# A change to a kernel

A Trainium2 kernel in raw Bass. Each change is traced through the code before it is run; then its result is given, and at the end why.

## The inputs

The reference program's inputs, by name, type and shape:

~~~text
x: float32 [4, 1024, 256]
ctx_1024: float32 [4, 77, 256]
mask_Bx1xSxS2_ff0: float32 [4, 1, 1024, 77]
L0_xattn_ln1_g: float32 [256]
L0_xattn_ln1_b: float32 [256]
L0_xattn_ln2_g: float32 [256]
L0_xattn_ln2_b: float32 [256]
L0_xattn_ln3_g: float32 [256]
L0_xattn_ln3_b: float32 [256]
L0_xattn_a1_wq: float32 [256, 256]
L0_xattn_a1_wk: float32 [256, 256]
L0_xattn_a1_wv: float32 [256, 256]
L0_xattn_a1_wo: float32 [256, 256]
L0_xattn_a1_bo: float32 [256]
L0_xattn_a2_wq: float32 [256, 256]
L0_xattn_a2_wk: float32 [256, 256]
L0_xattn_a2_wv: float32 [256, 256]
L0_xattn_a2_wo: float32 [256, 256]
L0_xattn_a2_bo: float32 [256]
L0_xattn_ff_w1: float32 [256, 2048]
L0_xattn_ff_b1: float32 [2048]
L0_xattn_ff_w2: float32 [1024, 256]
L0_xattn_ff_b2: float32 [256]
L0_xattn_d_q1: float32 [1]
L0_xattn_d_k1: float32 [1]
L0_xattn_d_v1: float32 [1]
L0_xattn_d_w1: float32 [1]
L0_xattn_d_q2: float32 [1]
L0_xattn_d_k2: float32 [1]
L0_xattn_d_v2: float32 [1]
L0_xattn_d_w2: float32 [1]
L1_xattn_ln1_w: float32 [256]
L1_xattn_ln2_w: float32 [256]
L1_xattn_Wq: float32 [256, 1024]
L1_xattn_Wk: float32 [256, 256]
L1_xattn_Wv: float32 [256, 256]
L1_xattn_Wo: float32 [1024, 256]
L1_xattn_Wgate: float32 [256, 1024]
L1_xattn_Wup: float32 [256, 1024]
L1_xattn_Wdown: float32 [1024, 256]
~~~

## The kernel

This version passes the check below. Parts that the changes do not touch are left out, as marked.

~~~python
from contextlib import ExitStack
import concourse.bass as bass
from concourse import mybir
F32 = mybir.dt.float32
BF16 = mybir.dt.bfloat16
I8 = mybir.dt.int8
I16 = mybir.dt.int16
F16 = mybir.dt.float16
U8 = mybir.dt.uint8
ALU = mybir.AluOpType
ACT = mybir.ActivationFunctionType
AX = mybir.AxisListType
B, S, D, M = 4, 1024, 256, 77
T = B * S
H = 16
DH = 16
HD, KV = 64, 4
P = 128
DC = D // P
CH = 256
NT = CH // P
U = T // CH
PARTS = S // CH
LEAD = PARTS
FF = 1024
FC = FF // P
HP = 80
HALF = 8 * HP
KT = S // P
ROWT = H * NT
AHEAD = 2
LAG = 5
SLOTS = 4
QW = 4 * M
BM = B * M
EXP_TANH_SET = 0
LN_EPS, RMS_EPS = 1e-5, 1e-6
PRE_ITEMS = [("tr", "A", 0.6, 0, None), ("q", "A", 1.9, 1.2, "tr"), ("k", "A", 1.9, 0, "tr"), ("v", "A", 1.9, 0, "tr")]
LOW_ITEMS = (
# ... lines 40 to 43 left out
HIGH_ITEMS = (
# ... lines 45 to 51 left out
BEHIND = {("high", "down"): ("low", "g", 0.1)}
ITEMS = {"pre": PRE_ITEMS, "low": LOW_ITEMS, "high": HIGH_ITEMS}
STARTS = {"pre": 2.0, "low": 2.0 * LAG + 3.5, "high": 0.5}
BANKS = 3
US_PER_HALF = 1.85
PAIR_GAP = 2.0
def item(items, name, n=0):
    return [i for i, x in enumerate(items) if x[0] == name][n]
def places(end):
    lo, hi = 0.1, 4.0
    for _ in range(30):
# ... lines 63 to 65 left out
        def ready(c):
# ... lines 67 to 69 left out
            if after:
                at_best = at[c][max(j for j in range(i) if ITEMS[c][j][0] == after)][1] + gap
            if name == "sc2" and i % 2 == item(LOW_ITEMS, "sc2") % 2 and ITEMS[c][i - 1][0] == "sc2":
                at_best = at[c][i - 1][1] + PAIR_GAP
            if (c, name) in BEHIND:
                other, group, gap = BEHIND[c, name]
                last = max(j for j, x in enumerate(ITEMS[other]) if x[0] == group)
                at_best = max(at_best, at[other][last][1] + gap if len(at[other]) > last else float("inf"))
            return max(at_best, at[c][-1][1] if i else 0.0, free[len(order) % BANKS])
        while any(len(at[c]) < len(ITEMS[c]) for c in ITEMS):
            able = {c: max(t, ready(c)) for c in ITEMS if len(at[c]) < len(ITEMS[c])}
            soon = min(able.values())
            left = lambda c: sum(x[2] for x in ITEMS[c][len(at[c]):])
            c = max((c for c in able if able[c] <= soon + 0.1), key=left)
            i = len(at[c])
            stop = able[c] + ITEMS[c][i][2] / US_PER_HALF * rate
# ... lines 86 to 91 left out
AT, ORDER = places(2 * ROWT - 1.5)
def banks(chains):
    out, last = {}, {}
    for k, (c, i) in enumerate(ORDER):
        if c in chains:
            out[c, i] = (k % BANKS, last.get(k % BANKS))
            last[k % BANKS] = (c, i)
    return out
def emptied(chain, engine, i):
    return sum(x[1] == engine for x in ITEMS[chain][:i + 1])
class Beside:
    def __init__(self, *parts):
        self.parts = [[float("-inf"), part] for part in parts]
    def until(self, half):
        while self.parts:
            part = min(self.parts, key=lambda x: x[0])
            if part[0] > half:
                break
            part[0] = next(part[1], None)
            if part[0] is None:
                self.parts.remove(part)
    def rest(self):
        self.until(float("inf"))
class Count:
    def __init__(self, sem, per, taken):
        self.sem, self.per, self.taken = sem, per, taken
    def wait(self, eng, u, k):
        eng.wait_ge(self.sem, u * self.per + (self.per + k))
        if eng.engine in (mybir.EngineType.Pool, mybir.EngineType.SP):
            self.plain(eng)
    def plain(self, eng):
        eng.sem_inc(self.taken, 1)
def xattn_pair(nc, a, out):
    ctx = ExitStack()
    with ctx:
        def sb(name, shape, dt):
            return ctx.enter_context(nc.sbuf_tensor(name, shape, dt))
        def pb(name, shape, dt):
            return ctx.enter_context(nc.psum_tensor(name, shape, dt))
        def sem(name):
            return ctx.enter_context(nc.semaphore(name))
        taken = sem("taken")
        counts = []
        def count(name, per):
            counts.append(Count(sem(name), per, taken))
            return counts[-1]
        def dram(name, shape, dt):
            return nc.dram_tensor(name, shape, dt, kind="Internal").ap()
        q_dram = dram("q_dram", (B, H, 32, S), BF16)
        k_dram = dram("k_dram", (B, H, 32, S), BF16)
        v_dram = dram("v_dram", (T, D), F16)
        k2_dram = dram("k2_dram", (B, P, 4 * QW), BF16)
        v2_dram = dram("v2_dram", (B, H * HP, P), BF16)
        k1_dram = dram("k1_dram", (B, P, 2 * KV * 2 * M), F32)
        vw_dram = dram("vw_dram", (B, H * HP, D), F32)
        def weight(name, rows, cols):
            return sb(name + "_sb", [P, rows // P, cols], F32)
        wq, wk, wv, wo = (weight("a1_w" + x, D, D) for x in "qkvo")
        wq2, wo2 = weight("a2_wq", D, D), weight("a2_wo", D, D)
        w1, w2 = weight("ff_w1", D, 2 * FF), weight("ff_w2", FF, D)
        Wq = weight("Wq", D, H * HD)
        Wgate, Wup, Wdown = weight("Wgate", D, FF), weight("Wup", D, FF), weight("Wdown", FF, D)
        ident = sb("ident", [P, P], F32)
        identb = sb("identb", [P, P], BF16)
        cols = sb("cols", [P, 8, DC], F32)
        b1c = sb("b1c", [P, 2 * FC], F32)
        rows = sb("rows", [P, 3, D], F32)
        raw = sb("raw", [P, 8], F32)
        inv = sb("inv", [P, 8], F32)
        der = sb("der", [P, 8], F32)
        DQ1, DK1, DV1, DW1, DQ2, DK2, DV2, DW2 = range(8)
        AL1, OSC1, AL2, OSC2 = range(4)
        minus1 = sb("minus1", [P, 1], F32)
        eps_half = sb("eps_half", [P, B], F32)
        QM = sb("QM", [P, 4, CH], BF16)
        KC = sb("KC", [P, 4, S], BF16)
        VB = sb("VB", [P, KT, D], F16)
        negmax = sb("negmax", [P, ROWT], F32)
        ebias = sb("ebias", [P, ROWT], F32)
        rowsum = sb("rowsum", [P, ROWT], F32)
        rowden = sb("rowden", [P, ROWT], F32)
        rowinv = sb("rowinv", [P, ROWT], F32)
        E = sb("E", [P, 2, S], F32)
        Pn = sb("Pn", [P, 2, S], I16)
        PT = sb("PT", [P, SLOTS, KT, CH], I16)
        OS = sb("OS", [P, CH], F32)
        oT = sb("oT", [P, DC, CH], F32)
        xa = sb("xa", [P, NT, D], F32)
        haT = sb("haT", [P, DC, CH], F32)
        sta = sb("sta", [P, NT, 6], F32)
        mva = sb("mva", [P, NT, 2], F32)
        rsa = sb("rsa", [P, NT], F32)
        q8 = sb("q8", [P, 2, 2 * CH], I8)
        qkb = sb("qkb", [P, 2, 2, CH], BF16)
        vh = sb("vh", [P, NT, D], F16)
        xs = sb("xs", [P, 2, NT, D], F32)
        xns = sb("xns", [P, 2, NT, D], F32)
        hTs = sb("hTs", [P, 2, DC, CH], F32)
        hids = sb("hids", [P, 2, FC, CH], F32)
        pps = sb("pps", [P, 2, NT, HALF], F32)
        pTs = sb("pTs", [P, 2, 5, CH], F32)
        scs = sb("scs", [P, 2, 3, 8, M], F32)
        st = sb("st", [P, B, 6], F32)
        mv = sb("mv", [P, B, 2], F32)
        va = sb("va", [P, B], F32)
        rs = sb("rs", [P, B], F32)
        nmx = sb("nmx", [P, 2, 3, 8], F32)
        lsum = sb("lsum", [P, 2, 3, 8], F32)
        rsum = sb("rsum", [P, 2, 3, 8], F32)
        o2T = sb("o2T", [P, DC, CH], F32)
        q28 = sb("q28", [P, 2, CH], I8)
# ... lines 203 to 210 left out
        VW = sb("VW", [P, 10, D], F32)
# ... lines 212 to 219 left out
        qc, qs = hid1[:, 0:4, :], hid1[:, 4:8, :]
        rowps = [pb(f"rowps{i}", [P, S], F32) for i in range(2)]
        outps = pb("outps", [P, CH * 2], F32)
        work = [pb(f"work{i}", [P, 2 * CH], F32) for i in range(BANKS)]
# ... lines 224 to 231 left out
        VWS = 4
# ... lines 233 to 249 left out
        v1T = z32[0:HD, 0:KV * BM].rearrange("p (g n) -> p g n", g=KV)
        weights_in = sem("weights_in")
        zeroed = sem("zeroed")
        scratch_zero = sem("scratch_zero")
        setup_dve = sem("setup_dve")
        setup_link = sem("setup_link")
        setup_emptied = sem("setup_emptied")
        setup_pool = sem("setup_pool")
        setup_act = sem("setup_act")
        setup_filled = sem("setup_filled")
        setup_ready = sem("setup_ready")
        setup_placed = sem("setup_placed")
        vw_stored = [sem(f"vw{i}_stored") for i in range(VWS)]
        basics_in = sem("basics_in")
        small_in = sem("small_in")
        context_in = sem("context_in")
        context_zero = sem("context_zero")
        basics_ready = sem("basics_ready")
        pads = sem("pads")
        xa_in = count("xa_in", 16)
        a_bn = count("a_bn", 1)
        a_stats = count("a_stats", 1)
        a_rstd = count("a_rstd", 3)
        a_normed = count("a_normed", 1)
        a_filled = count("a_filled", len(PRE_ITEMS))
        a_emptied = count("a_emptied", len(PRE_ITEMS))
        a_bf16 = count("a_bf16", 3)
        qk_out = count("qk_out", 64)
        v_out = count("v_out", 16)
        k_in = [count(f"k{i}_in", 16) for i in range(4)]
        q_in = [count(f"q{i}_in", 64) for i in range(4)]
        v_in = [count(f"vb{i}_in", 16) for i in range(4)]
        row_filled = count("row_filled", ROWT)
        row_max = count("row_max", ROWT)
        row_bias = count("row_bias", ROWT)
        row_exp = count("row_exp", ROWT)
        row_den = count("row_den", ROWT)
        row_inv = count("row_inv", ROWT)
        row_round = count("row_round", ROWT)
        turned_in = [count(f"turned{i}_in", 16 * H) for i in range(2)]
        probs_used = count("probs_used", H)
        o_ready = count("o_ready", 4)
        o_out = [count(f"o{i}_out", 64) for i in range(4)]
        x_in = count("x_in", 16)
        low_tables = count("low_tables", 32)
        l_filled = count("l_filled", len(LOW_ITEMS))
        l_act = count("l_act", emptied("low", "A", 999))
        l_dve = count("l_dve", emptied("low", "D", 999))
        l_stats = count("l_stats", 2)
        l_rstd = count("l_rstd", 4)
        l_normed = count("l_normed", 2)
        l_biased = count("l_biased", 3)
        q2_ready = count("q2_ready", 1)
        LOW_LINKS = 14
        l_link = count("l_link", LOW_LINKS)
        l_diff = count("l_diff", 4)
        l_exp = count("l_exp", 4)
        rounded = count("rounded", 4)
        l_probs = count("l_probs", 4)
        gelu_ready = count("gelu_ready", 2)
        rope_in = count("rope_in", 32)
        k1_in = count("table1_in", 16)
        mask_in = count("mask_in", 16)
        vw_in = count("vw_in", 32)
        h_filled = count("h_filled", len(HIGH_ITEMS))
        h_act = count("h_act", emptied("high", "A", 999))
        h_dve = count("h_dve", emptied("high", "D", 999))
# ... lines 317 to 319 left out
        HIGH_LINKS = 6
# ... lines 321 to 333 left out
        BASIC_LOADS = 3 + 1
        SMALL_LOADS = 8 + 8
        CONTEXT_LOADS = 4 + 5
        OTHER_LOADS = 9 + 3 + 1
        BASIC_ZEROS = 8
        VW_ITEMS = B * H // 2
        SETUP_ITEMS = 18 + VW_ITEMS
        setup_at = lambda n: 4 + n
        def later(part):
            for half in part:
                yield half + setup_at(SETUP_ITEMS) + 2
        STEP = {"pre": False, "attn": False, "old": False, "low": False, "high": False, "more": False, "setup": False}
        def all_steps(eng, step, before_attention=lambda: None, before_last=lambda: None):
            def loop(first, last, **parts):
                parts = {**STEP, **parts}
                if last - first == 1:
                    step(first, parts)
                    return
                with eng.Fori(0, last - first) as i:
                    step(i + first, parts)
            loop(-LEAD, 0, pre=True)
            before_attention()
            loop(0, 1, pre=True, attn=True, more=True, setup=True)
            loop(1, 2, pre=True, attn=True, more=True, old=True, low=True)
            loop(2, U - LEAD, pre=True, attn=True, more=True, old=True, low=True, high=True)
            before_last()
            loop(U - LEAD, U - 1, attn=True, more=True, old=True, low=True, high=True)
            loop(U - 1, U, attn=True, old=True, low=True, high=True)
            loop(U, U + 1, old=True, low=True, high=True)
            loop(U + 1, U + 2, high=True)
        def side(parts, eng, v, pre=None, low=None, high=None, setup=None):
            runs = [c for c in ITEMS if parts[c]]
            if parts["setup"]:
                return Beside(setup(), later(pre(eng, v + LEAD, runs)))
            return Beside(*[f(eng, v + d, runs) for c, d, f in (("pre", LEAD, pre), ("low", -1, low), ("high", -2, high))
                            if parts[c] and f])
        def tiles(parts, n):
            return parts["old"] if n < 0 else parts["attn"] if n < ROWT else parts["attn"] and parts["more"]
        def pre_load(sp, unit, u):
            a_normed.wait(sp, u, 0)
            a_filled.wait(sp, u, 1 - len(PRE_ITEMS))
            sp.dma_start(xa[:], a["x"].rearrange("b s n -> (b s) n")[tok(unit * CH, CH), :]
                         .rearrange("(t p) n -> p t n", p=P)).then_inc(xa_in.sem, 16)
# ... lines 377 to 389 left out
        def queries(sp, v, h):
            unit = v if h < H else v + 1
            row_filled.wait(sp, v, NT * (h - 3))
            h = h % H
            sp.dma_start(QM[32 * (h % 4):32 * (h % 4) + 32, h % 4, :],
                         q_dram[bass.ds(unit // PARTS, 1), h:h + 1, :, bass.ds(unit % PARTS * CH, CH)]
                         .rearrange("b h r n -> (b h) r n")).then_inc(q_in[h % 4].sem, 16)
        def keys(sp, unit, quad):
            sp.dma_start(KC[:, quad, :], k_dram[bass.ds(unit // PARTS, 1), 4 * quad:4 * quad + 4]
                         .rearrange("b h r n -> (b h) r n")).then_inc(k_in[quad].sem, 16)
        def values_in(sp, unit, quad):
            sp.dma_start(VB[:, :, quad * 4 * DH:(quad + 1) * 4 * DH],
                         v_dram[tok(unit // PARTS * S, S), quad * 4 * DH:(quad + 1) * 4 * DH]
                         .rearrange("(t p) n -> p t n", p=P)).then_inc(v_in[quad].sem, 16)
        def attn_sync(sp, v, parts, beside):
            def output(quad):
                o_ready.wait(sp, v, quad + 1)
                if quad == 0:
                    l_filled.wait(sp, v - 1, 1)
                for j in range(4):
                    h = (4 * quad + j) % H
                    sp.dma_start(oT[DH * (h % 8):DH * (h % 8) + DH, h // 8, :], OS[32 * j:32 * j + DH, :]
                                 ).then_inc(o_out[j].sem, 16)
            def turn(n):
                g, e = n // 2, n % 2
                row_round.wait(sp, v, n + 1)
                if e == 0:
                    probs_used.wait(sp, v, g - SLOTS + 1)
                sp.dma_start_transpose(PT[:, g % SLOTS, :, e * P:(e + 1) * P].bitcast(BF16), Pn[:, e, :].bitcast(BF16)
                                       ).then_inc(turned_in[e].sem, 16)
# ... lines 420 to 479 left out
        def _(sp):
            for c in counts:
                sp.sem_inc(c.sem, c.per)
            def load(loads, arrived):
                for dst, src in loads:
                    sp.dma_start(dst, src, allow_slow_non_contiguous=dst.shape[-1] <= 2 * FC and src.ndim == 2
                                 ).then_inc(arrived, 16)
# ... lines 487 to 550 left out
            def step(v, parts):
                beside = side(parts, sp, v, pre_sync, low_sync, high_sync, setup_sync)
                if parts["attn"] or parts["old"]:
                    attn_sync(sp, v, parts, beside)
                beside.rest()
            def before_attention():
                sp.wait_ge(scratch_zero, 16 * BASIC_ZEROS)
                qk_out.wait(sp, LEAD - 1, qk_out.per)
                v_out.wait(sp, LEAD - 1, v_out.per)
                for h in range(3):
                    queries(sp, 0, h)
                for quad in range(4):
                    keys(sp, 0, quad)
                for quad in range(3):
                    values_in(sp, 0, quad)
            load(context_loads, context_in)
            all_steps(sp, step, before_attention)
            xa_in.wait(sp, U, 16)
            y_out.wait(sp, U - 1, 16)
        def pre_pool(pool, u, runs):
            yield 1.5
            a_stats.wait(pool, u, 1)
            nc.gpsimd.tensor_scalar(rsa[:], mva[:, :, 1], LN_EPS, 1.0, ALU.add, ALU.mult).then_inc(a_rstd.sem, 1)
            a_rstd.wait(pool, u, 1)
            nc.gpsimd.tensor_tensor(rsa[:], rsa[:], eps_half[:, 0:NT], ALU.pow).then_inc(a_rstd.sem, 2)
            for i, dst in ((1, qkb[:, 0].rearrange("p m n -> p (m n)")), (2, qkb[:, 1].rearrange("p m n -> p (m n)")),
                           (3, vh[:].rearrange("p t n -> p (t n)"))):
                yield AT["pre"][i][2] + 0.6
                if i == 1:
                    qk_out.wait(pool, u, 0)
                    v_out.wait(pool, u, 0)
                a_emptied.wait(pool, u, 1 + i)
                nc.gpsimd.tensor_copy(dst, q8[:, i % 2, :]).then_inc(a_bf16.sem, 1)
        def attn_pool(pool, v, parts, beside):
            def bias(n):
                row_max.wait(pool, v, n + 1)
                n = n % ROWT
                nc.gpsimd.tensor_tensor(ebias[:, n:n + 1], negmax[:, n:n + 1], der[:, AL1:AL1 + 1], ALU.mult
                                        ).then_inc(row_bias.sem, 1)
            def inverse(n):
                row_exp.wait(pool, v, n + 1)
                nc.gpsimd.tensor_tensor(rowden[:, n:n + 1], rowsum[:, n:n + 1], raw[:, DW1:DW1 + 1], ALU.mult
                                        ).then_inc(row_den.sem, 1)
                row_den.wait(pool, v, n + 1)
                nc.gpsimd.tensor_tensor(rowinv[:, n:n + 1], rowden[:, n:n + 1], minus1[:], ALU.pow
                                        ).then_inc(row_inv.sem, 1)
            if not parts["old"]:
                for n in range(AHEAD):
                    bias(n)
            for n in range(ROWT):
                if parts["attn"]:
                    inverse(n)
                beside.until(2 * n)
                if tiles(parts, n + AHEAD):
                    bias(n + AHEAD)
                beside.until(2 * n + 1)
        def norm_scale(pool, u, layer, mv, va, rs, stats, rstd, n, rms):
            stats.wait(pool, u, n + 1)
            step = (4 if rms else 2) * n
            if rms:
                nc.gpsimd.tensor_tensor(va, mv[:, :, 0], mv[:, :, 0], ALU.mult).then_inc(rstd.sem, 1)
                rstd.wait(pool, u, step + 1)
                nc.gpsimd.tensor_tensor(va, va, mv[:, :, 1], ALU.add).then_inc(rstd.sem, 1)
                rstd.wait(pool, u, step + 2)
                nc.gpsimd.tensor_scalar(va, va, RMS_EPS, 1.0, ALU.add, ALU.mult).then_inc(rstd.sem, 1)
                rstd.wait(pool, u, step + 3)
            else:
                nc.gpsimd.tensor_scalar(va, mv[:, :, 1], LN_EPS, 1.0, ALU.add, ALU.mult).then_inc(rstd.sem, 1)
                rstd.wait(pool, u, step + 1)
            nc.gpsimd.tensor_tensor(rs, va, eps_half[:, 0:NT], ALU.pow).then_inc(rstd.sem, 1)
        def low_pool(pool, u, runs):
            at = lambda name, n=0: AT["low"][item(LOW_ITEMS, name, n)][2]
            def add_bias(i):
                nc.gpsimd.tensor_tensor(x0, x0, rows[:, i:i + 1, :].broadcast_to([P, NT, D]), ALU.add
                                        ).then_inc(l_biased.sem, 1)
            yield AT["low"][0][0] - 1.5
            x_in.wait(pool, u, 16)
            add_bias(0)
            yield at("wo") + 0.6
            norm_scale(pool, u, 0, mv[:, 0:NT], va[:, 0:NT], rs[:, 0:NT], l_stats, l_rstd, 0, False)
            yield at("wo") + 2.6
            l_normed.wait(pool, u, 1)
            add_bias(1)
            yield at("q2") + 0.3
            l_act.wait(pool, u, emptied("low", "A", item(LOW_ITEMS, "q2")))
            nc.gpsimd.tensor_copy(q2T[:], q28[:]).then_inc(q2_ready.sem, 1)
            for n in range(4):
                t, half = n // 2, n % 2
                yield (at("sc2", 2 * n + 5) if n < 2 else at("sc2", 7) + 2 * n - 2) + 0.6
                rounded.wait(pool, u, n + 1)
                nc.gpsimd.tensor_copy(
                    ppb[:, t, HALF * half:HALF * half + HALF].rearrange("p (h k) -> p h k", k=HP)[:, :, 0:M], p8[:, n % 2]
                ).then_inc(l_probs.sem, 1)
# ... lines 644 to 648 left out
        def high_pool(pool, u, runs):
            at = lambda name, n=0: AT["high"][item(HIGH_ITEMS, name, n)][2]
            half_mv, half_va, half_rs = mv[:, NT:2 * NT], va[:, NT:2 * NT], rs[:, NT:2 * NT]
            def less_max(n):
                max_ready.wait(pool, u, n + 1)
                nc.gpsimd.tensor_tensor(sc1[:, n % 3], sc1[:, n % 3],
                                        nmx[:, 1, n % 3, :].unsqueeze(2).broadcast_to([P, 8, M]),
                                        ALU.add).then_inc(h_diff.sem, 1)
            def probs(n):
                hf, t = n // 2, n % 2
                recip_ready.wait(pool, u, n + 1)
                if n == 2:
                    h_filled.wait(pool, u, item(HIGH_ITEMS, "pt0", 2) + 1)
                nc.gpsimd.tensor_tensor(pp1[:, t, :].rearrange("p (h k) -> p h k", k=HP)[:, :, 0:M], sc1[:, n % 3],
                                        rsum[:, 1, n % 3, :].unsqueeze(2).broadcast_to([P, 8, M]),
                                        ALU.mult).then_inc(h_probs.sem, 1)
            yield at("ffo") + 0.6
            norm_scale(pool, u, 1, half_mv, half_va, half_rs, h_stats, h_rstd, 0, True)
            for hf in range(2):
                for t in range(2):
# ... lines 669 to 673 left out
            yield at("pv1") + 0.6
            norm_scale(pool, u, 1, half_mv, half_va, half_rs, h_stats, h_rstd, 1, True)
            for i in range(4):
                yield at("up", i) + 0.5
                h_dve.wait(pool, u, emptied("high", "D", item(HIGH_ITEMS, "up", i)))
                h = hid1[:, 2 * i:2 * i + 2, :].rearrange("p c n -> p (c n)")
                nc.gpsimd.tensor_tensor(h, hid0[:, 2 * i:2 * i + 2, :].rearrange("p c n -> p (c n)"), h, ALU.mult
                                        ).then_inc(silu_ready.sem, 1)
        @block.gpsimd
        def _(pool):
            nc.gpsimd.memset(pps[:], 0.0).then_inc(zeroed, 1)
            nc.gpsimd.memset(eps_half[:], -0.5).then_inc(setup_pool, 1)
            nc.gpsimd.memset(minus1[:], -1.0).then_inc(setup_pool, 1)
            nc.gpsimd.memset(q8[:], 0).then_inc(setup_pool, 1)
            pool.wait_ge(basics_ready, 1)
            def setup_pool_part():
                yield 1
                pool.wait_ge(setup_dve, 2)
                nc.gpsimd.tensor_scalar(va[0:M, :], mv[0:M, :, 1], RMS_EPS, 1.0, ALU.add, ALU.mult).then_inc(setup_pool, 1)
                pool.wait_ge(setup_pool, 4)
                nc.gpsimd.tensor_tensor(rs[0:M, :], va[0:M, :], eps_half[0:M, :], ALU.pow).then_inc(setup_pool, 1)
            def step(v, parts):
                beside = side(parts, pool, v, pre_pool, low_pool, high_pool, setup_pool_part)
                if parts["attn"] or parts["old"]:
                    attn_pool(pool, v, parts, beside)
                beside.rest()
                if parts["setup"]:
                    pool.wait_ge(weights_in, 16 * OTHER_LOADS)
                    pool.wait_ge(setup_emptied, SETUP_ITEMS)
                    nc.gpsimd.memset(ppb.rearrange("p t (h k) -> p (t h) k", k=HP)[:, :, M:HP], 0.0).then_inc(pads, 1)
                    nc.gpsimd.memset(pp1.rearrange("p t (h k) -> p (t h) k", k=HP)[:, :, M:HP], 0.0).then_inc(pads, 1)
                    pool.wait_ge(pads, 2)
            all_steps(pool, step)
        def exp_table(act):
            act.add_instruction(mybir.InstLoadActFuncSet(act_func_set_id=EXP_TANH_SET, name=nc.get_next_instruction_name(),
                                                         engine=act.engine))
        def scaled(ps, dst, gain, bias):
            for c in range(DC):
                if bias is None:
                    ins = nc.scalar.activation(dst[:, c, :], ps[:, c * CH:(c + 1) * CH], ACT.Copy, scale=cols[:, gain, c:c + 1])
                else:
                    ins = nc.scalar.activation(dst[:, c, :], ps[:, c * CH:(c + 1) * CH], ACT.Identity,
                                               bias=cols[:, bias, c:c + 1], scale=cols[:, gain, c:c + 1])
            return ins
        def pre_act(act, u, runs):
            place = banks(runs)
            for i, (name, *_) in enumerate(PRE_ITEMS):
# ... lines 721 to 726 left out
                step = {"q": DQ1, "k": DK1, "v": DV1}[name]
                a_bf16.wait(act, u, max(i - 2, 0))
                nc.scalar.activation(q8[:, i % 2, :], ps[:], ACT.Copy,
                                     scale=inv[:, step:step + 1]).then_inc(a_emptied.sem, 1)
        def attn_act(act, v, parts, beside):
            def exponent(n):
                row_bias.wait(act, v, n + 1)
                row_round.wait(act, v, n - 1)
                nc.scalar.activation(E[:, n % 2, :], rowps[n % 2][:], ACT.Exp, bias=ebias[:, n:n + 1],
                                     scale=der[:, AL1:AL1 + 1], accum_out=rowsum[:, n:n + 1]).then_inc(row_exp.sem, 1)
            def output(quad):
                probs_used.wait(act, v, 4 * (quad + 1))
                for j in range(4):
                    o_out[j].wait(act, v, 16 * quad)
                nc.scalar.activation(OS[:], outps[:, 0:CH], ACT.Copy, scale=der[:, OSC1:OSC1 + 1]).then_inc(o_ready.sem, 1)
            for n in range(ROWT):
                if parts["attn"]:
# ... lines 744 to 749 left out
        def low_act(act, u, runs):
# ... lines 751 to 753 left out
            def bank(name, n=0):
                i = k(name, n)
                l_filled.wait(act, u, i + 1)
                return work[place["low", i][0]]
# ... lines 758 to 762 left out
            for n in range(4):
                yield at("sc2", 2 * n + 1) + 1
                l_diff.wait(act, u, n + 1)
                nc.scalar.activation(sc0[:, n % 3], sc0[:, n % 3], ACT.Exp, scale=der[:, AL2:AL2 + 1]).then_inc(l_exp.sem, 1)
            for c in range(0, 5, 2):
                yield at("pt2", c)
                nc.scalar.copy(pTb[:, 2 * c:2 * c + 2, :].rearrange("p c n -> p (c n)"),
                               bank("pt2", c)[:, 0:CH].bitcast(BF16)).then_inc(l_act.sem, 1)
            yield at("o2")
            nc.scalar.activation(o2T[:].rearrange("p c n -> p (c n)"), bank("o2")[:], ACT.Copy, scale=der[:, OSC2:OSC2 + 1]
                                 ).then_inc(l_act.sem, 1)
            yield at("tr1")
            scaled(bank("tr1"), hT0, 4, 5).then_inc(l_act.sem, 1)
            for i in range(4):
# ... lines 777 to 781 left out
                for e in range(2):
                    m = 2 * i + e
                    ins = nc.scalar.activation(hid0[:, m, :], ps[:, e * CH:(e + 1) * CH], ACT.Identity,
                                               bias=b1c[:, FC + m:FC + m + 1])
                ins.then_inc(l_act.sem, 1)
            l_act.wait(act, u, emptied("low", "A", k("g", 3)))
# ... lines 788 to 790 left out
        def high_act(act, u, runs):
# ... lines 792 to 794 left out
            def bank(name, n=0):
                i = k(name, n)
                h_filled.wait(act, u, i + 1)
                return work[place["high", i][0]]
            yield at("tr2")
            scaled(bank("tr2"), hT1, 6, None).then_inc(h_act.sem, 1)
            for hf in range(2):
                for t in range(2):
# ... lines 803 to 810 left out
            yield at("tr3")
            scaled(bank("tr3"), hT1, 7, None).then_inc(h_act.sem, 1)
            for i in range(4):
                yield at("gate", i)
# ... lines 815 to 819 left out
        def _(act):
# ... lines 821 to 825 left out
            for dst, src in small:
                act.dma_start(dst, src, allow_slow_non_contiguous=True).then_inc(small_in, 16)
            act.wait_ge(small_in, 16 * SMALL_LOADS)
            act.wait_ge(basics_in, 16 * BASIC_LOADS)
            nc.scalar.activation(identb[:], ident[:], ACT.Copy).then_inc(setup_act, 1)
            act.wait_ge(basics_ready, 1)
            exp_table(act)
            def step(v, parts):
                beside = side(parts, act, v, pre_act, low_act, high_act, lambda: iter(()))
                if parts["attn"] or parts["old"]:
                    attn_act(act, v, parts, beside)
                beside.rest()
                if parts["setup"]:
                    act.wait_ge(weights_in, 16 * OTHER_LOADS)
            all_steps(act, step)
        def pre_dve(dve, u, runs):
            yield 1
            xa_in.wait(dve, u, 16)
            for t in range(NT):
                ins = nc.vector.bn_stats(sta[:, t, :], xa[:, t, :])
            ins.then_inc(a_bn.sem, 1)
            a_bn.wait(dve, u, 1)
            a_bn.plain(dve)
            for t in range(NT):
                ins = nc.vector.bn_aggr(mva[:, t, :], sta[:, t, :])
            ins.then_inc(a_stats.sem, 1)
            yield 2
            a_rstd.wait(dve, u, 3)
            a_stats.wait(dve, u, 1)
            for t in range(NT):
                ins = nc.vector.tensor_scalar(xa[:, t, :], xa[:, t, :], mva[:, t, 0:1], rsa[:, t:t + 1],
                                              ALU.subtract, ALU.mult)
            ins.then_inc(a_normed.sem, 1)
        def attn_dve(dve, v, parts, beside):
            def biggest(n):
                row_filled.wait(dve, v, n + 1)
                n = n % ROWT
                nc.vector.tensor_reduce(negmax[:, n:n + 1], rowps[n % 2][:], AX.X, ALU.max, negate=True
                                        ).then_inc(row_max.sem, 1)
            def rounded_probs(n):
                row_inv.wait(dve, v, n + 1)
                turned_in[n % 2].wait(dve, v, 16 * (n // 2))
                n = n % ROWT
                nc.vector.tensor_scalar(Pn[:, n % 2, :], E[:, n % 2, :], rowinv[:, n:n + 1], 255.0, ALU.mult, ALU.min
                                        ).then_inc(row_round.sem, 1)
            if not parts["old"]:
                for n in range(AHEAD):
                    biggest(n)
            for n in range(ROWT):
                if tiles(parts, n - 1):
                    rounded_probs(n - 1)
                beside.until(2 * n)
                if tiles(parts, n + AHEAD):
                    biggest(n + AHEAD)
                beside.until(2 * n + 1)
        def norm(dve, u, x, xn, at, rms, layer, stats, rstd, normed, n, link):
            for t in range(NT):
                ins = nc.vector.bn_stats(st[:, NT * layer + t, :], x[:, t, :])
            link(ins)
            stats.plain(dve)
            for t in range(NT):
                ins = nc.vector.bn_aggr(mv[:, NT * layer + t, :], st[:, NT * layer + t, :])
            ins.then_inc(stats.sem, 1)
            yield at + 2
            rstd.wait(dve, u, (4 if rms else 2) * (n + 1))
            stats.wait(dve, u, n + 1)
            for t in range(NT):
                r = rs[:, NT * layer + t:NT * layer + t + 1]
                if rms:
                    ins = nc.vector.tensor_scalar(xn[:, t, :], x[:, t, :], r, None, ALU.mult)
                else:
                    ins = nc.vector.tensor_scalar(xn[:, t, :], x[:, t, :], mv[:, NT * layer + t, 0:1], r,
                                                  ALU.subtract, ALU.mult)
            ins.then_inc(normed.sem, 1)
        def low_dve(dve, u, runs):
# ... lines 901 to 903 left out
            links = [0]
            def link(ins):
                links[0] += 1
                ins.then_inc(l_link.sem, 1)
                l_link.wait(dve, u, links[0])
            def bank(name, n=0):
                i = k(name, n)
                l_filled.wait(dve, u, i + 1)
                return work[place["low", i][0]]
            def residual(name):
                ps = bank(name)[:].rearrange("p (t n) -> p t n", t=NT)
                nc.vector.tensor_tensor(x0, ps, x0, ALU.add).then_inc(l_dve.sem, 1)
                l_dve.wait(dve, u, emptied("low", "D", k(name)))
            def softmax_quantised(n):
                l_exp.wait(dve, u, n + 1)
                link(nc.vector.tensor_reduce(lsum[:, 0, n % 3, :], sc0[:, n % 3], AX.X, ALU.add))
                link(nc.vector.reciprocal(rsum[:, 0, n % 3, :], lsum[:, 0, n % 3, :]))
                l_probs.wait(dve, u, max(n - 1, 0))
                nc.vector.scalar_tensor_tensor(out=p8[:, n % 2], in0=sc0[:, n % 3], scalar=inv[:, DW2:DW2 + 1],
                                               in1=rsum[:, 0, n % 3, :].unsqueeze(2).broadcast_to([P, 8, M]),
                                               op0=ALU.mult, op1=ALU.mult).then_inc(rounded.sem, 1)
            yield at("wo")
            l_biased.wait(dve, u, 1)
            residual("wo")
            yield from norm(dve, u, x0, xn0, at("wo"), False, 0, l_stats, l_rstd, l_normed, 0, link)
            for n in range(6):
                if n < 4:
                    for q in range(2):
                        yield at("sc2", 2 * n + q)
                        ps = bank("sc2", 2 * n + q)[:, 0:QW].rearrange("p (h k) -> p h k", h=4)
                        ins = nc.vector.tensor_reduce(nmx[:, 0, n % 3, 4 * q:4 * q + 4], ps, AX.X, ALU.max, negate=True)
                    if n >= 3:
                        rounded.wait(dve, u, n - 2)
                    link(ins)
                    for q in range(2):
                        ps = work[place["low", k("sc2", 2 * n + q)][0]][:, 0:QW].rearrange("p (h k) -> p h k", h=4)
# ... lines 940 to 967 left out
        def high_dve(dve, u, runs):
# ... lines 969 to 971 left out
            links = [0]
            def link(ins):
                links[0] += 1
                ins.then_inc(h_link.sem, 1)
                h_link.wait(dve, u, links[0])
            def bank(name, n=0):
                i = k(name, n)
                h_filled.wait(dve, u, i + 1)
                return work[place["high", i][0]]
            def residual(name, dst, x):
                ps = bank(name)[:].rearrange("p (t n) -> p t n", t=NT)
                nc.vector.tensor_tensor(dst, ps, x, ALU.add).then_inc(h_dve.sem, 1)
                h_dve.wait(dve, u, emptied("high", "D", k(name)))
            def turn_queries(hf):
                for i in range(2):
                    yield at(f"wq{hf}", i)
                    ps = bank(f"wq{hf}", i)[:].rearrange("p (m n) -> p m n", m=2)
                    if hf == 0 and i == 0:
                        rope_in.wait(dve, u, 32)
                    for dst, r in ((qc, 0), (qs, 1)):
                        ins = nc.vector.tensor_tensor(dst[:, 2 * i:2 * i + 2, :], ps,
                                                      rope[:, r:r + 1, :].broadcast_to([P, 2, CH]), ALU.mult)
                    ins.then_inc(h_dve.sem, 1)
            def scores(hf):
                for t in range(2):
                    n = 2 * hf + t
                    for q in range(2):
                        yield at(f"sc{hf}", 2 * t + q)
                        ps = bank(f"sc{hf}", 2 * t + q)[:, 0:QW].rearrange("p (h k) -> p h k", h=4)
                        if q == 0:
                            h_probs.wait(dve, u, max(n - 2, 0))
                        if n == 0 and q == 0:
                            mask_in.wait(dve, u, 16)
# ... lines 1005 to 1008 left out
                    h_dve.wait(dve, u, emptied("high", "D", k(f"sc{hf}", 2 * t + 1)))
                    nc.vector.tensor_reduce(nmx[:, 1, n % 3, :], sc1[:, n % 3], AX.X, ALU.max, negate=True
                                            ).then_inc(max_ready.sem, 1)
            def sums(hf):
                for t in range(2):
                    n = 2 * hf + t
                    yield at(f"sc{hf}", 3) + 1.6 + t
                    h_exp.wait(dve, u, n + 1)
                    link(nc.vector.tensor_reduce(lsum[:, 1, n % 3, :], sc1[:, n % 3], AX.X, ALU.add))
                    nc.vector.reciprocal(rsum[:, 1, n % 3, :], lsum[:, 1, n % 3, :]).then_inc(recip_ready.sem, 1)
            def turned(hf):
                yield at(f"pt{hf}", 1)
                nc.vector.tensor_copy(pT1[:, 2:4, :].rearrange("p c n -> p (c n)"), bank(f"pt{hf}", 1)[:]).then_inc(h_dve.sem, 1)
            def beside_each_other(*parts):
                parts = [[next(p), p] for p in parts]
                while parts:
                    part = min(parts, key=lambda x: x[0])
                    yield part[0]
                    part[0] = next(part[1], None)
                    parts = [p for p in parts if p[0] is not None]
            yield at("ffo")
            l_biased.wait(dve, u, 3)
            residual("ffo", x1, x0)
            y_out.wait(dve, u, 0)
            yield from norm(dve, u, x1, xn1, at("ffo"), True, 1, h_stats, h_rstd, h_normed, 0, link)
            yield from turn_queries(0)
            yield from scores(0)
            yield from beside_each_other(sums(0), turn_queries(1))
            yield from turned(0)
            yield from scores(1)
            def product(hf):
                yield at(f"pv{hf}")
                residual(f"pv{hf}", x1, x1)
            yield from beside_each_other(sums(1), product(0))
            yield from turned(1)
            yield from product(1)
            yield from norm(dve, u, x1, xn1, at("pv1"), True, 1, h_stats, h_rstd, h_normed, 1, link)
            for i in range(4):
                yield at("up", i)
                h_act.wait(dve, u, emptied("high", "A", k("gate", i)))
                h = hid0[:, 2 * i:2 * i + 2, :].rearrange("p c n -> p (c n)")
                nc.vector.scalar_tensor_tensor(out=h, in0=h, scalar=1.0, in1=bank("up", i)[:], op0=ALU.add, op1=ALU.mult
                                               ).then_inc(h_dve.sem, 1)
            yield at("down")
            residual("down", xn1, x1)
            assert links[0] == HIGH_LINKS, links[0]
        @block.vector
        def _(dve):
            links = [0]
            def link(ins):
                links[0] += 1
                ins.then_inc(setup_link, 1)
                dve.wait_ge(setup_link, links[0])
            nc.vector.memset(QM[:].rearrange("p h n -> p (h n)").bitcast(F32), 0.0).then_inc(zeroed, 1)
            nc.vector.memset(outps[:], 0.0).then_inc(zeroed, 1)
            dve.wait_ge(basics_in, 16 * BASIC_LOADS)
            dve.wait_ge(small_in, 16 * SMALL_LOADS)
            link(nc.vector.reciprocal(inv[:], raw[:]))
            link(nc.vector.tensor_tensor(der[:, AL1:AL1 + 1], raw[:, DQ1:DQ1 + 1], raw[:, DK1:DK1 + 1], ALU.mult))
            link(nc.vector.tensor_scalar(der[:, AL1:AL1 + 1], der[:, AL1:AL1 + 1], DH ** -0.5, None, ALU.mult))
            link(nc.vector.scalar_tensor_tensor(out=der[:, OSC1:OSC1 + 1], in0=raw[:, DV1:DV1 + 1], scalar=float(2 ** 24),
                                                in1=raw[:, DW1:DW1 + 1], op0=ALU.mult, op1=ALU.mult))
            link(nc.vector.tensor_tensor(der[:, AL2:AL2 + 1], raw[:, DQ2:DQ2 + 1], raw[:, DK2:DK2 + 1], ALU.mult))
            link(nc.vector.tensor_scalar(der[:, AL2:AL2 + 1], der[:, AL2:AL2 + 1], DH ** -0.5, None, ALU.mult))
            link(nc.vector.tensor_tensor(der[:, OSC2:OSC2 + 1], raw[:, DV2:DV2 + 1], raw[:, DW2:DW2 + 1], ALU.mult))
            dve.wait_ge(setup_link, links[0])
            dve.sem_inc(basics_ready, 1)
            def setup_dve_part():
                yield 1
                dve.wait_ge(context_in, 16 * CONTEXT_LOADS)
                dve.wait_ge(scratch_zero, 16 * BASIC_ZEROS)
                for b in range(B):
                    link(nc.vector.bn_stats(st[0:M, b, :], ctxs[:, b, :]))
                    link(nc.vector.bn_aggr(mv[0:M, b, :], st[0:M, b, :]))
                link(nc.vector.tensor_tensor(va[0:M, :], mv[0:M, :, 0], mv[0:M, :, 0], ALU.mult))
                nc.vector.tensor_tensor(mv[0:M, :, 1], va[0:M, :], mv[0:M, :, 1], ALU.add).then_inc(setup_dve, 2)
                yield 2
                dve.wait_ge(setup_pool, 5)
                for b in range(B):
                    ins = nc.vector.tensor_scalar(ctxn[:, b, :], ctxs[:, b, :], rs[0:M, b:b + 1], None, ALU.mult)
                ins.then_inc(setup_dve, 1)
                n = [0]
                due = lambda: setup_at(n[0]) + 1
                def empty(ins):
                    n[0] += 1
                    ins.then_inc(setup_emptied, 1)
                def bank():
                    dve.wait_ge(setup_filled, n[0] + 1)
                    return work[n[0] % 2]
                for c in range(DC):
                    yield due()
                    empty(nc.vector.tensor_copy(ctxT[:, c, :], bank()[:, 0:BM]))
                for c in range(DC):
                    yield due()
                    empty(nc.vector.tensor_scalar(kvT[:, c, :], bank()[:, 0:BM], cols[:, 6, c:c + 1], None, ALU.mult))
                for m in range(2):
                    yield due()
                    empty(nc.vector.tensor_scalar(k28[:, m, :], bank()[:, 0:BM], inv[:, DK2:DK2 + 1], None, ALU.mult))
                dve.wait_ge(setup_emptied, n[0])
                nc.vector.tensor_copy(k2b, k28).then_inc(setup_ready, 1)
                for i in range(2):
                    yield due()
                    empty(nc.vector.tensor_scalar(v28[:, 2 * i:2 * i + 2, :],
                                                  bank()[0:M, :].rearrange("p (b n) -> p b n", b=2), inv[0:M, DV2:DV2 + 1],
                                                  None, ALU.mult))
                dve.wait_ge(setup_emptied, n[0])
                nc.vector.tensor_copy(v2b, v28).then_inc(setup_ready, 1)
# ... lines 1116 to 1118 left out
                for m in range(2):
                    yield due()
                    ps = bank()
                    link(nc.vector.tensor_tensor(krot[:, m, :], k1s[:, m, :], kcos, ALU.mult))
                    link(nc.vector.tensor_tensor(kpr[:, m, :], ps[:, 0:BM], ksin, ALU.mult))
                    empty(nc.vector.tensor_tensor(krot[:, m, :], krot[:, m, :], kpr[:, m, :], ALU.add))
                for m in range(2):
                    yield due()
                    ins = nc.vector.tensor_scalar(kpr[:, m, :], bank()[:, 0:BM], -1.0, None, ALU.mult)
                    empty(ins)
                dve.wait_ge(setup_emptied, n[0])
# ... lines 1130 to 1144 left out
            def step(v, parts):
                beside = side(parts, dve, v, pre_dve, low_dve, high_dve, setup_dve_part)
                if parts["attn"] or parts["old"]:
                    attn_dve(dve, v, parts, beside)
                beside.rest()
                if parts["setup"]:
                    dve.wait_ge(weights_in, 16 * OTHER_LOADS)
            all_steps(dve, step)
        def turn_tiles(ps, src):
            for c in range(DC):
                for t in range(NT):
                    ins = nc.tensor.transpose(ps[:, c * CH + t * P:c * CH + (t + 1) * P], src[:, t, c * P:(c + 1) * P], ident[:])
            return ins
        def project_T(ps, w, m0, src):
            for e in range(2):
                for c in range(DC):
                    ins = nc.tensor.matmul(ps[:, e * CH:(e + 1) * CH], w[:, c, (m0 + e) * P:(m0 + e + 1) * P], src[:, c, :],
                                           start=(c == 0), stop=(c == DC - 1))
            return ins
        def project_rows(ps, src, w, chunks, at, filled_sem, w0=0, whole=False):
            for t in range(NT):
                for c in range(chunks):
                    if c % 4 == 0 and (t or c) and not whole:
                        yield at[0] + (at[1] - at[0]) * (t + c / chunks) / NT
                    ins = nc.tensor.matmul(ps[:, t * D:(t + 1) * D], src[:, c, t * P:(t + 1) * P], w[:, w0 + c, :],
                                           start=(c == 0), stop=(c == chunks - 1))
            ins.then_inc(filled_sem, 1)
# ... lines 1172 to 1199 left out
        def attn_pe(pe, v, parts, beside):
            def values(g):
                h = g % H
                quarter = 32 * (h % 4)
                if h % 4 == 0:
                    v_in[h // 4].wait(pe, v, 16 * (1 + g // H))
                    o_ready.wait(pe, v, g // 4)
                for sm in turned_in:
                    sm.wait(pe, v, 16 * (g + 1))
                for kt in range(KT):
                    ins = nc.tensor.matmul(outps[quarter:quarter + DH, 0:CH], VB[:, kt, h * DH:(h + 1) * DH],
                                           PT[:, h % SLOTS, kt, :].bitcast(F16), start=(kt == 0), stop=(kt == KT - 1))
                ins.then_inc(probs_used.sem, 1)
            def row(n):
                h, t = n // NT, n % NT
                if n % (4 * NT) == 0:
                    k_in[h % H // 4].wait(pe, v, 16 * (1 + n // ROWT))
                if t == 0:
                    q_in[h % 4].wait(pe, v, 16 * (h // 4 + 1))
                row_exp.wait(pe, v, n - 1)
                h = h % H
                for e in range(2):
                    ins = nc.tensor.matmul(rowps[n % 2][:, e * (S // 2):(e + 1) * (S // 2)], QM[:, h % 4, t * P:(t + 1) * P],
                                           KC[:, h // 4, e * (S // 2):(e + 1) * (S // 2)], start=True, stop=True)
                ins.then_inc(row_filled.sem, 1)
# ... lines 1225 to 1234 left out
        def low_pe(pe, u, runs):
# ... lines 1236 to 1238 left out
            for i, (name, *_) in enumerate(LOW_ITEMS):
# ... lines 1240 to 1253 left out
                elif name == "sc2":
# ... lines 1255 to 1258 left out
                    nc.tensor.matmul(ps[:, 0:QW], q2T[:, q // 2, t * P:(t + 1) * P], K2[:, q, :],
                                     start=True, stop=True).then_inc(l_filled.sem, 1)
                elif name == "pt2":
                    if m == 0:
# ... lines 1263 to 1348 left out
                def bank():
                    if n[0] >= 2:
                        pe.wait_ge(setup_emptied, n[0] - 1)
                    return work[n[0] % 2]
                def fill(ins):
                    n[0] += 1
                    ins.then_inc(setup_filled, 1)
                def turn(src, c):
                    ps = bank()
                    for b in range(B):
                        ins = nc.tensor.transpose(ps[:, b * M:(b + 1) * M], src[:, b, c * P:(c + 1) * P], ident[0:M, 0:M])
                    fill(ins)
                def project(w, m, src, width, part=P):
                    ps = bank()
                    for c in range(DC):
                        ins = nc.tensor.matmul(ps[0:part, 0:width], w[:, c, m * part:(m + 1) * part], src[:, c, :],
                                               start=(c == 0), stop=(c == DC - 1))
                    fill(ins)
# ... lines 1367 to 1418 left out
            def step(v, parts):
                beside = side(parts, pe, v, pre_pe, low_pe, high_pe, setup_pe)
                if parts["attn"] or parts["old"]:
                    attn_pe(pe, v, parts, beside)
                beside.rest()
                if parts["setup"]:
                    pe.wait_ge(weights_in, 16 * OTHER_LOADS)
            all_steps(pe, step, before_last=lambda: a_emptied.wait(pe, U, 0))
def constants():
# ... lines 1428 to 1438 left out
    return {"ident": np.eye(P, dtype=np.float32), "rotT": np.ascontiguousarray(rot.T),
            "kcos": np.ascontiguousarray(np.tile(two(cos)[:, :M], (1, B))),
            "ksin": np.ascontiguousarray(np.tile(two(sin)[:, :M], (1, B))), "rcos": two(cos), "rsin": two(sin)}
def kernel(**inputs):
# ... lines 1443 to 1447 left out
    for name, v in {**inputs, **constants()}.items():
        v = np.ascontiguousarray(v)
        arrays[f"in_{name}"] = v
        args[name] = nc.dram_tensor(f"in_{name}", v.shape, mybir.dt.from_np(v.dtype), kind="ExternalInput").ap()
    out = nc.dram_tensor("out", (B, S, D), F32, kind="ExternalOutput").ap()
# ... lines 1453 to 1456 left out
~~~

## The check

Each version is built for the chip and then run in the instruction-level simulator with its race detector on. The run must end, and the outputs must be finite and agree with the reference within bounds. A version can fail by a data race, a semaphore race, a deadlock, NaN or inf, wrong values, a read of memory that it has not written, or a refusal by the build. The simulator fills memory that was never written with NaN and refuses most reads of bytes that still belong to an earlier tile. The race detector takes semaphore waits and drains, with what follows from them, as order. Queue order serves between TensorE's matmuls and transposes, except in the row-tile case below; on another engine it does not order a compute instruction's write after an earlier compute instruction's read, whatever the distance. It also counts as data races, when nothing orders them, two engines on one PSUM bank and 32-partition quadrant, reads included; two matmuls from different row tiles of one tiling mode into one bank and quadrant; and two Pool instructions in which different Q7 cores both read or both write the same 16 partitions, the cores being counted from each operand's start partition. A wait on an engine's compute instruction covers its earlier compute instructions. Most reads of SBUF or PSUM bytes last written under another tensor's name are refused, padding included.

## Change 1, to the kernel above

~~~diff
--- before.py
+++ after.py
@@ -160,13 +160,13 @@
         inv = sb("inv", [P, 8], F32)
         der = sb("der", [P, 8], F32)
         DQ1, DK1, DV1, DW1, DQ2, DK2, DV2, DW2 = range(8)
-        AL1, OSC1, AL2, OSC2 = range(4)
+        AL1, OSC1, AL2, OSC2, NAL1 = range(5)
         minus1 = sb("minus1", [P, 1], F32)
         eps_half = sb("eps_half", [P, B], F32)
         QM = sb("QM", [P, 4, CH], BF16)
         KC = sb("KC", [P, 4, S], BF16)
         VB = sb("VB", [P, KT, D], F16)
-        negmax = sb("negmax", [P, ROWT], F32)
+        scaled_row = sb("scaled_row", [P, 2, S], BF16)
         ebias = sb("ebias", [P, ROWT], F32)
         rowsum = sb("rowsum", [P, ROWT], F32)
         rowden = sb("rowden", [P, ROWT], F32)
@@ -280,7 +280,6 @@
         q_in = [count(f"q{i}_in", 64) for i in range(4)]
         v_in = [count(f"vb{i}_in", 16) for i in range(4)]
         row_filled = count("row_filled", ROWT)
-        row_max = count("row_max", ROWT)
         row_bias = count("row_bias", ROWT)
         row_exp = count("row_exp", ROWT)
         row_den = count("row_den", ROWT)
@@ -582,11 +581,6 @@
                 a_emptied.wait(pool, u, 1 + i)
                 nc.gpsimd.tensor_copy(dst, q8[:, i % 2, :]).then_inc(a_bf16.sem, 1)
         def attn_pool(pool, v, parts, beside):
-            def bias(n):
-                row_max.wait(pool, v, n + 1)
-                n = n % ROWT
-                nc.gpsimd.tensor_tensor(ebias[:, n:n + 1], negmax[:, n:n + 1], der[:, AL1:AL1 + 1], ALU.mult
-                                        ).then_inc(row_bias.sem, 1)
             def inverse(n):
                 row_exp.wait(pool, v, n + 1)
                 nc.gpsimd.tensor_tensor(rowden[:, n:n + 1], rowsum[:, n:n + 1], raw[:, DW1:DW1 + 1], ALU.mult
@@ -594,15 +588,10 @@
                 row_den.wait(pool, v, n + 1)
                 nc.gpsimd.tensor_tensor(rowinv[:, n:n + 1], rowden[:, n:n + 1], minus1[:], ALU.pow
                                         ).then_inc(row_inv.sem, 1)
-            if not parts["old"]:
-                for n in range(AHEAD):
-                    bias(n)
             for n in range(ROWT):
                 if parts["attn"]:
                     inverse(n)
                 beside.until(2 * n)
-                if tiles(parts, n + AHEAD):
-                    bias(n + AHEAD)
                 beside.until(2 * n + 1)
         def norm_scale(pool, u, layer, mv, va, rs, stats, rstd, n, rms):
             stats.wait(pool, u, n + 1)
@@ -860,8 +849,8 @@
             def biggest(n):
                 row_filled.wait(dve, v, n + 1)
                 n = n % ROWT
-                nc.vector.tensor_reduce(negmax[:, n:n + 1], rowps[n % 2][:], AX.X, ALU.max, negate=True
-                                        ).then_inc(row_max.sem, 1)
+                nc.vector.tensor_scalar(scaled_row[:, n % 2, :], rowps[n % 2][:], der[:, NAL1:NAL1 + 1], 3.0e38, ALU.mult, ALU.min,
+                                        accum_out=ebias[:, n:n + 1]).then_inc(row_bias.sem, 1)
             def rounded_probs(n):
                 row_inv.wait(dve, v, n + 1)
                 turned_in[n % 2].wait(dve, v, 16 * (n // 2))
@@ -1066,6 +1055,7 @@
             link(nc.vector.reciprocal(inv[:], raw[:]))
             link(nc.vector.tensor_tensor(der[:, AL1:AL1 + 1], raw[:, DQ1:DQ1 + 1], raw[:, DK1:DK1 + 1], ALU.mult))
             link(nc.vector.tensor_scalar(der[:, AL1:AL1 + 1], der[:, AL1:AL1 + 1], DH ** -0.5, None, ALU.mult))
+            link(nc.vector.tensor_scalar(der[:, NAL1:NAL1 + 1], der[:, AL1:AL1 + 1], -1.0, None, ALU.mult))
             link(nc.vector.scalar_tensor_tensor(out=der[:, OSC1:OSC1 + 1], in0=raw[:, DV1:DV1 + 1], scalar=float(2 ** 24),
                                                 in1=raw[:, DW1:DW1 + 1], op0=ALU.mult, op1=ALU.mult))
             link(nc.vector.tensor_tensor(der[:, AL2:AL2 + 1], raw[:, DQ2:DQ2 + 1], raw[:, DK2:DK2 + 1], ALU.mult))
~~~

### Trace

1. The hunks in order.
   - `NAL1 = 4` is a new column of `der` [P, 8].
   - `negmax` (32 fp32 columns) goes, and `scaled_row` [P, 2, S] BF16 arrives.
   - The count `row_max` goes.
   - Pool `bias(n)`, its prologue and its loop call go.
   - DVE `biggest(n)` becomes a `tensor_scalar` with `accum_out=ebias[:, n:n + 1]` that raises `row_bias`.
   - Setup gains one linked write of `der[:, NAL1]`.

2. Names and counts. Counter bases are set by `for c in counts: sp.sem_inc(c.sem, c.per)`, so a count fewer needs no other edit. No printed line still names `row_max` or `negmax`. `row_bias` keeps its `ROWT` = 32 per unit: one DVE instruction per row where Pool had one. `attn_act` is partly left out, but `exponent` prints its wait, `row_bias.wait(act, v, n + 1)`.

3. Values. Per element the result is score · NAL1, with NAL1 = -AL1. If the accumulator folds with op1, min, it holds min(-AL1·x) = -AL1·max(x), which is the old `negmax · AL1`. 3.0e38 is below the largest fp32 and is neutral for min, also if it acts as a seed. This needs AL1 ≥ 0; AL1 is the product of two quantisation steps and `DH ** -0.5`. Would the fold be a sum instead? The Trainium skill does not say which op folds for `tensor_scalar`; the neutral second scalar only makes sense for a fold by op1. A residual risk stays here. If the fold saw bf16-rounded values, the bias would shift slightly, but `rowsum` from the same Exp divides it out again in `rowinv`.

4. Operand legality. The input `rowps[n % 2][:]` is PSUM fp32, 1024 elements, the same range that the removed `tensor_reduce` read. There is one tensor input, so the PSUM chapter of the Trainium skill, which allows VectorE at most one tensor input from PSUM, is satisfied. Outputs are SBUF: bf16 data and an fp32 accumulator column. `der[:, NAL1:NAL1 + 1]` is a [P, 1] fp32 pointer scalar beside an immediate. Everything starts at partition 0, and there are not two SBUF tensor inputs. This accumulator is fp32, so no low-precision builder check concerns it.

5. First read of the new names. `der[:, NAL1]` is written by DVE in a `link(...)`, right after the linked scaling of `der[:, AL1]`. Each `link` does `dve.wait_ge(setup_link, links[0])`, so AL1 has landed before it is read, and NAL1 before the next op. The VectorE page warns that the DRAIN does not make a same-engine read-after-write safe; these semaphore waits cover both pairs. `links[0]` is counted at trace time, so one more link shifts later values together. `setup_dve_part` and `setup_pe` are partly left out; the visible gate for other engines is `basics_ready`. `scaled_row` is never read.

6. `ebias` read-after-write, n = 0. DVE raises `row_bias` by 1 on completion; ACT waits for base + 1, then reads `ebias[:, 0:1]`. n = 17: wait for base + 18. n = 31: base + 32. For n + AHEAD ≥ 32, `biggest` takes `n % ROWT`, and the absolute `row_filled.wait(dve, v, n + 1)` comes before that reduction. The counter simply continues, so rows 32 and 33 are rows 0 and 1 of the next unit.

7. `ebias` write-after-read across units: can row 32 overwrite column 0 while ACT still reads it? `biggest(32)` waits for `row_filled` 33; PE's `row(32)` waits `row_exp.wait(pe, v, n - 1)` = 31, so exponents 0 to 30 are complete, row 0 among them. That chain orders the column.

8. `scaled_row[:, n % 2]` rewrite. Take n = 2 after n = 0. `biggest(2)` waits for row 2 filled; PE row 2 waits for `row_exp` 1; ACT exponent 0 waited for `row_bias` 1, raised by `biggest(0)`. Thus the first write is complete before the second. n = 31 against 29 runs through the same three waits. At n = 0 and 1 in the prologue the slots differ.

9. PSUM banks of `rowps`. Each tensor is 4 KiB, two banks. PE fills, DVE reads, ACT reads. DVE starts after `row_filled`; ACT starts after `row_bias`, now raised by the DVE reader itself; PE refills after `row_exp`. The three engines stay in series per tensor, so no bank collision opens.

10. Lost orders: Pool's wait on `row_max` and ACT's indirect wait on Pool are gone. Which accesses leaned on them?
   - `rowsum[:, n]` rewritten by ACT against Pool's read: `row_round.wait(act, v, n - 1)` requires `rounded_probs` up to n - 2, which waited `row_inv`, after Pool's read. At row 32 that covers rows to 30.
   - `rowden` and `rowinv` reuse: `row_exp` follows `row_round`, which follows `row_inv`; a row 32 later is well behind.
   - `q8`: ACT waits on `a_bf16` itself. `rsa`, `va`, `rs`: Pool waits on `a_stats`, `l_stats` or `h_stats`, raised by DVE after its older reads.
   - `p8`: `l_probs.wait(dve, ...)`. `sc1`, `nmx` and `rsum` of the high chain: `h_probs.wait(dve, u, max(n - 2, 0))`.
   - `q28`: Pool's `q2_ready`, then PE, then `l_filled` before ACT rewrites.
   
   The shared `hid0` has its deciding lines partly left out in `low_act` and `high_act`; nothing printed rests on the removed link.

11. Progress. `biggest` sits at the same place in the DVE stream with the same wait, and Pool loses a wait. The chain PE row → DVE → ACT → PE is shorter by one engine, so no new cycle can form. In the `old`-only and high-only steps `tiles(...)` or `attn` suppresses the same calls as before, and DVE's prologue `if not parts["old"]` still feeds rows 0 and 1.

12. Space. `scaled_row` takes 2 · 1024 · 2 = 4096 bytes per partition and `negmax` returned 128: growth 3968. The buffers between `q28` and `VW` and the builder's scratch setting are left out, so the total cannot be formed; a refusal for space remains possible but unshown.

13. Weighing. No fault follows from printed lines. The riskiest new access is DVE's `accum_out` write of `ebias`, now read directly by ACT; it is closed by `row_bias.wait(act, v, n + 1)` forward and by `row_exp.wait(pe, v, n - 1)` with `row_filled` backward. What is left is the fold operation first and the space second. The forecast is that the version should pass.

Verdict before the run: it passes the check (chance of passing: 77 in 100).

### Result

The version passed the check. It also gave the right result on a Trainium2 chip.

## Why change 1 passed

A near version failed with a data race:

~~~text
RaceCondition: Single-core race (core 0)
WRITE(scaled_row) without proper synchronization with prior op WRITE(scaled_row) which is DVE instruction #35, but this WRITE is only synchronized with DVE instructions through #34.
[cut]
~~~

From that version to this one:

~~~diff
--- before.py
+++ after.py
@@ -167,5 +167,5 @@
         KC = sb("KC", [P, 4, S], BF16)
         VB = sb("VB", [P, KT, D], F16)
-        scaled_row = sb("scaled_row", [P, S], BF16)
+        scaled_row = sb("scaled_row", [P, 2, S], BF16)
         ebias = sb("ebias", [P, ROWT], F32)
         rowsum = sb("rowsum", [P, ROWT], F32)
@@ -850,5 +850,5 @@
                 row_filled.wait(dve, v, n + 1)
                 n = n % ROWT
-                nc.vector.tensor_scalar(scaled_row[:], rowps[n % 2][:], der[:, NAL1:NAL1 + 1], 3.0e38, ALU.mult, ALU.min,
+                nc.vector.tensor_scalar(scaled_row[:, n % 2, :], rowps[n % 2][:], der[:, NAL1:NAL1 + 1], 3.0e38, ALU.mult, ALU.min,
                                         accum_out=ebias[:, n:n + 1]).then_inc(row_bias.sem, 1)
             def rounded_probs(n):
~~~

The place most likely to break was the throwaway output `scaled_row`: nothing reads it, so no consumer's semaphore protects it, yet `biggest` writes it for every row. The prologue issues `biggest(0)` and `biggest(1)` back to back, and the second waits only for `row_filled`. PE's `row(1)` waits on `row_exp` with n - 1 = 0, so it depends on no exponent and hence not on `biggest(0)`.

With one shared buffer [P, S], those two writes hit the same bytes unordered. The near version's message says exactly that: the later write of `scaled_row` is synchronized with DVE only "through #34", while the prior write is #35. The pair is likely rows 0 and 1; in general n and n - 1.

The line `nc.vector.tensor_scalar(scaled_row[:, n % 2, :], ...` makes the distance two rows. Then `biggest(2)` waits for `row_filled` 3, PE's `row(2)` waited for `row_exp` 1, and ACT's `exponent(0)` waited for `row_bias` 1, raised by `biggest(0)` on completion.

The deciding rule, that queue order on DVE does not order two writes, comes from the message; the code supplies the chain. The pass is consistent with an accumulator that folds by min, though `rowsum` divides a shift of the bias out again, so it does not measure the fold exactly; the chip run gave the right result.

The trace in hindsight. Step 8 decided it: its chain from `biggest(0)` through `row_bias`, `exponent(0)`, `row_exp` and PE's row 2 orders writes two rows apart, and in this version only those share a slot. It passed over the prologue pair with "the slots differ", which is the whole remedy, without stating that one slot would race.

Step 10 is false in "Pool's wait on `row_max` and ACT's indirect wait on Pool are gone": the wait that is gone is ACT's direct one, on the `row_bias` that Pool raised in `bias`; ACT still depends on Pool indirectly, since `row_round.wait(act, v, n - 1)` follows `row_inv`, as that step's first bullet itself uses.

Step 3 left the fold operation open and step 12 the space; the pass settles the space and shows that the fold gives a usable bias. Step 13 called the `ebias` write the riskiest new access, but the near version broke at `scaled_row`. Steps 2, 5, 10 and 12 touched left-out lines.

To carry over. When a reduction is replaced by an instruction that also writes a full-size output nobody reads, trace the semaphore chain between successive writes of that output, and give it as many slots as the chain's distance in rows.
